# A change to a kernel

A Trainium2 kernel in Tile for eight cores. Each change is traced through the code before it is run; then its result is given, and at the end why.

## The inputs

From the reference program:

~~~python
kernel_name = 'mk_seq_postln_d1_jaxref_r2_72dee5'
_drawn_inputs = setup_float32
def setup_float32(seed: int=0):
    np.random.seed(seed)
    _w = jnp.asarray
    def _L0_attn_setup():
        import jax, jax.numpy as jnp
        import numpy as np
        D_MODEL = 512
        NUM_HEADS = 16
        B, S = (1, 2048)
        key = jax.random.key(0)
        kx, kq, kk, kv, ko = jax.random.split(key, 5)
        std = (1.0 / D_MODEL) ** 0.5
        def trunc(k):
            return std * jax.random.truncated_normal(k, -3.0, 3.0, (D_MODEL, D_MODEL), dtype=jnp.float32)
        return {'x': jax.random.normal(kx, (B, S, D_MODEL), dtype=jnp.float32), 'W_Q': trunc(kq), 'W_K': trunc(kk), 'W_V': trunc(kv), 'W_O': trunc(ko)}
    _L0_attn_in = _L0_attn_setup()
    def _L0_ffn_setup():
        import jax, jax.numpy as jnp
        import numpy as np
        B, S, D, E = (2, 1024, 512, 8)
        key = jax.random.key(0)
        ks = jax.random.split(key, 5)
        x = jax.random.normal(ks[0], (B, S, D), dtype=jnp.float32)
        router_w = jax.random.normal(ks[1], (E, D), dtype=jnp.float32) * 0.02
        router_b = jnp.zeros((E,), dtype=jnp.float32)
        expert_w = jax.random.normal(ks[2], (E, D, D), dtype=jnp.float32) * 0.02
        expert_b = jnp.zeros((E, D), dtype=jnp.float32)
        return {'x': x, 'router_w': router_w, 'router_b': router_b, 'expert_w': expert_w, 'expert_b': expert_b}
    _L0_ffn_in = _L0_ffn_setup()
    _d = {'L0_attn_x': _L0_attn_in['x'], 'L0_attn_W_Q': _L0_attn_in['W_Q'], 'L0_attn_W_K': _L0_attn_in['W_K'], 'L0_attn_W_V': _L0_attn_in['W_V'], 'L0_attn_W_O': _L0_attn_in['W_O'], 'L0_ffn_router_w': _L0_ffn_in['router_w'], 'L0_ffn_router_b': _L0_ffn_in['router_b'], 'L0_ffn_expert_w': _L0_ffn_in['expert_w'], 'L0_ffn_expert_b': _L0_ffn_in['expert_b']}
    _x0 = _d['L0_attn_x']
    _d['L0_attn_x'] = jax.random.normal(jax.random.fold_in(jax.random.key(0), 1), (8, 1024, 512), dtype=_x0.dtype)
    del _x0
    return _d
def setup_float32(seed=0):
    import zlib
    import numpy as np
    out = dict(_drawn_inputs(seed))
    spreads = {'L0_ffn_router_b': (0.0, 0.1), 'L0_ffn_expert_b': (0.0, 0.347)}
    factors = {}
    for name, (base, spread) in spreads.items():
        noise = np.random.default_rng([zlib.crc32(name.encode()), seed]).standard_normal(out[name].shape)
        drawn = base * np.exp(spread * noise) if base else spread * noise
        out[name] = jnp.asarray(drawn.astype(out[name].dtype))
    for name, factor in factors.items():
        out[name] = (out[name] * factor).astype(out[name].dtype)
    return out
def setup_inputs():
    return {k: jnp.asarray(v).astype(jnp.bfloat16) for k, v in setup_float32(0).items()}
~~~

## The kernel

This version passes the check below.

~~~python
from collections import deque
from contextlib import ExitStack
from concourse import mybir
import concourse.bass as bass
from concourse.libnrt import ArmIdentity
from concourse.replica_groups import get_dma_mask_from_physical
ALL = ("core_a", "core_b", "hbm")
def input_shard_spec():
    return {
        "L0_attn_x": (ALL, None, None),
        "L0_ffn_expert_w": (ALL, None, None),
    }
GROUPS = [(0, 1, 2, 3), (4, 5, 6)]
GOF = {t: g for g, ts in enumerate(GROUPS) for t in ts}
NGS = [len(ts) + 7 for ts in GROUPS]
NG = max(NGS)
PER = [2.4, 1.4, 1.4, 1.8, 1.8]
BLOCKS = [(0, 256), (256, 256), (512, 256), (768, 128), (896, 128)]
BY_LOGICAL = {a.logical: a for a in (ArmIdentity(k, n=128) for k in range(128))}
def mask_to_0(arm, r):
    base = arm.logical - arm.logical % 8
    return get_dma_mask_from_physical(int(BY_LOGICAL[base + r]), int(BY_LOGICAL[base]))
def kernel(tc, ins, outs):
    nc = tc.nc
    bf = mybir.dt.bfloat16
    f32 = mybir.dt.float32
    ACT = mybir.ActivationFunctionType
    ALU = mybir.AluOpType
    AX = mybir.AxisListType
    out = outs[0]
    x = ins["L0_attn_x"].rearrange("b s d -> (b s) d")
    W = [ins["L0_attn_W_" + c] for c in "QKVO"]
    rw, rb = ins["L0_ffn_router_w"], ins["L0_ffn_router_b"]
    ew, eb = ins["L0_ffn_expert_w"], ins["L0_ffn_expert_b"]
    NT = 8
    groups = [list(range(8))]
    with ExitStack() as st:
        cst = st.enter_context(tc.sbuf_pool(name="cst", bufs=1))
        wk = st.enter_context(tc.sbuf_pool(name="wk", bufs=2))
        xgp = st.enter_context(tc.sbuf_pool(name="xgp", bufs=1))
        pp = st.enter_context(tc.sbuf_pool(name="pp", bufs=3))
        ps_s = st.enter_context(tc.psum_pool(name="ps_s", bufs=5))
        ps_m = st.enter_context(tc.psum_pool(name="ps_m", bufs=3))
        dr = st.enter_context(tc.tile_pool(name="dr", bufs=1, space=bass.MemoryType.DRAM))
        ident = cst.tile([128, 128], bf, name="ident")
        ones = cst.tile([128, 128], bf, name="ones")
        desc = cst.tile([128, 8], f32, name="desc")
        mhalf = cst.tile([128, 1], f32, name="mhalf")
        i32 = mybir.dt.int32
        trii = cst.tile([128, 128], bf, name="trii")
        tri = cst.tile([128, 128], bf, name="tri")
        thr = cst.tile([128, 8, 4], f32, name="thr")
        low = cst.tile([128, 8, 8], f32, name="low")
        tix = cst.tile([128, NG, 8], f32, name="tix")
        ohall = cst.tile([128, NT, 8], bf, name="ohall")
        wall = cst.tile([128, NT], f32, name="wall")
        ohpad = cst.tile([128, 2, 128], bf, name="ohpad")
        ebp = cst.tile([128, 512], bf, name="ebp")
        rbb = cst.tile([128, 8], bf, name="rbb")
        xn = cst.tile([128, NT, 512], bf, name="xn")
        wn = cst.tile([128, 4, 4, 512], bf, name="wn")
        en = cst.tile([128, 4, 512], bf, name="en")
        xv = x.rearrange("(t p) d -> p t d", p=128)
        def wv(i):
            return W[i].rearrange("(t p) d -> p t d", p=128)
        nc.sync.dma_start(out=xn[:, 0:2], in_=xv[:, 0:2])
        nc.scalar.dma_start(out=wn[:, 0], in_=wv(0))
        nc.sync.dma_start(out=wn[:, 1], in_=wv(1))
        nc.scalar.dma_start(out=wn[:, 2], in_=wv(2))
        nc.sync.dma_start(out=xn[:, 2:NT], in_=xv[:, 2:NT])
        nc.sync.dma_start(out=wn[:, 3], in_=wv(3))
        nc.sync.dma_start(out=en[:], in_=ew[0].rearrange("(t p) d -> p t d", p=128))
        rwn = cst.tile([8, 512], bf, name="rwn")
        nc.sync.dma_start(out=rwn[:], in_=rw[:, :])
        nc.vector.memset(ebp[:], 0.0)
        nc.sync.dma_start(out=ebp[0:8, :], in_=eb[:, :])
        nc.sync.dma_start(out=rbb[:], in_=rb[:].unsqueeze(0).to_broadcast([128, 8]))
        zer = cst.tile([128, 512], bf, name="zer")
        nc.vector.memset(zer[:], 0.0)
        nc.vector.memset(ones[:], 1.0)
        nc.vector.memset(mhalf[:], -0.5)
        nc.gpsimd.affine_select(out=ident[:], in_=ones[:], pattern=[[-1, 128]], compare_op=ALU.is_equal, fill=0.0, base=0, channel_multiplier=1)
        nc.vector.memset(ohpad[:], 0.0)
        nc.gpsimd.affine_select(out=tri[:], in_=ones[:], pattern=[[1, 128]], compare_op=ALU.is_gt, fill=0.0, base=0, channel_multiplier=-1)
        nc.gpsimd.affine_select(out=trii[:], in_=ones[:], pattern=[[1, 128]], compare_op=ALU.is_ge, fill=0.0, base=0, channel_multiplier=-1)
        nc.vector.memset(low[:], 1.0)
        nc.gpsimd.affine_select(out=low[:], in_=low[:], pattern=[[1, 8], [-1, 8]], compare_op=ALU.is_gt, fill=0.0, base=0, channel_multiplier=0)
        nc.gpsimd.iota(thr[:], pattern=[[0, 8], [128, 4]], base=0, channel_multiplier=0, allow_small_or_imprecise_dtypes=True)
        nc.gpsimd.iota(tix[:], pattern=[[1, NG], [0, 8]], base=0, channel_multiplier=0, allow_small_or_imprecise_dtypes=True)
        nc.gpsimd.iota(desc[:], pattern=[[-1, 8]], base=8, channel_multiplier=0, allow_small_or_imprecise_dtypes=True)
        xT = cst.tile([128, 4, 1024], bf, name="xT")
        wT = cst.tile([128, 4, 4, 512], bf, name="wT")
        eT = cst.tile([128, 4, 512], bf, name="eT")
        eTall = cst.tile([128, 8, 2048], bf, name="eTall")
        rwT = cst.tile([128, 4, 8], bf, name="rwT")
        QK = cst.tile([128, 4, 2, 1024], bf, name="QK")
        V = cst.tile([128, NT, 16, 33], bf, name="V")
        nc.vector.memset(V[:, :, :, 32:33], 1.0)
        rcall = cst.tile([128, NT, 16], f32, name="rcall")
        x1 = cst.tile([128, NT, 512], bf, name="x1")
        gat = [dr.tile([8, 128, 512], bf, name=f"gat{t}")[:].rearrange("r p f -> p r f") for t in range(3)]
        gat += [wn[:, 0:2].rearrange("p a b f -> p (a b) f"), wn[:, 2:4].rearrange("p a b f -> p (a b) f")]
        gat += [cst.tile([128, 8, 512], bf, name=f"gat{t}")[:] for t in range(5, 8)]
        xs = [dr.tile([n * 128, 512], bf, name=f"xs{g}") for g, n in enumerate(NGS)]
        ys = [dr.tile([n * 128, 512], bf, name=f"ys{g}") for g, n in enumerate(NGS)]
        yg = xn
        sloti = cst.tile([128, NT], i32, name="sloti")
        tei = [cst.tile([128, n], i32, name=f"tei{g}") for g, n in enumerate(NGS)]
        evac = [0]
        def copy_alt(o, i):
            evac[0] += 1
            if evac[0] % 2:
                nc.vector.tensor_copy(o, i)
            else:
                nc.scalar.copy(o, i)
        def transpose4(dst, srcs, cp):
            p = ps_m.tile([128, 4, 128], bf, name="tp", tag="m")
            for j, s in enumerate(srcs):
                nc.tensor.transpose(p[:, j], s, ident[:])
            cp(dst, p[:])
        def do_xT(t, cp):
            transpose4(xT[:, :, t * 128:(t + 1) * 128], [xn[:, t, c * 128:(c + 1) * 128] for c in range(4)], cp)
        def do_wT(i, c, cp):
            transpose4(wT[:, i, c].rearrange("p (t o) -> p t o", t=4), [wn[:, i, t, c * 128:(c + 1) * 128] for t in range(4)], cp)
        def do_qk(hg, t0, n, cp):
            for i0 in range(0, n, 256):
                pq = ps_m.tile([128, 2, 256], f32, name="pq", tag="m")
                ts = slice(t0 + i0, t0 + i0 + 256)
                for i in range(2):
                    for c in range(4):
                        nc.tensor.matmul(pq[:, i], wT[:, i, c, hg * 128:(hg + 1) * 128], xT[:, c, ts], start=c == 0, stop=c == 3)
                cp(QK[:, hg, :, ts], pq[:])
        def do_v(t, cp):
            pv = ps_m.tile([128, 512], f32, name="pv", tag="m")
            for c in range(4):
                nc.tensor.matmul(pv[:], xT[:, c, t * 128:(t + 1) * 128], wT[:, 2, c], start=c == 0, stop=c == 3)
            cp(V[:, t, :, 0:32], pv[:].rearrange("p (h d) -> p h d", h=16))
        vcp = nc.vector.tensor_copy
        st.enter_context(tc.manual_schedule(engines={mybir.EngineType.PE, mybir.EngineType.SP}))
        for t in range(2):
            do_xT(t, copy_alt)
        for i in range(2):
            for c in range(4):
                do_wT(i, c, copy_alt)
        for hg in range(4):
            do_qk(hg, 0, 256, vcp)
        for c in range(4):
            do_wT(2, c, copy_alt)
        for t in range(2):
            do_v(t, vcp)
        with tc.collective(replica_groups=groups, shared_outs=[eTall[:]] + gat, sems=NT + 1) as cc:
            def expert_bcast():
                inc = cc.remote_dma_broadcast_einops(eTall[:], eT[:].rearrange("p c o -> p (c o)"), remote_sem=cc.sems[NT], repeat="R p f -> S p R f")
                cc.wait_inc(cc.sems[NT], inc, acquire=[eTall[:]])
            def do_eT(c):
                transpose4(eT[:, c].rearrange("p (t o) -> p t o", t=4), [en[:, t, c * 128:(c + 1) * 128] for t in range(4)], vcp)
            def do_rwT():
                p = ps_m.tile([128, 4, 8], bf, name="tpr", tag="m")
                for c in range(4):
                    nc.tensor.transpose(p[:, c], rwn[:, c * 128:(c + 1) * 128], ident[0:8, 0:8])
                vcp(rwT[:], p[:])
            def layernorm(dst, h):
                st6 = wk.tile([128, 6], f32, name="st6")
                mv = wk.tile([128, 2], f32, name="mv")
                rs = wk.tile([128, 1], f32, name="rs")
                nc.vector.bn_stats(st6[:], h)
                nc.vector.bn_aggr(mv[:], st6[:])
                nc.vector.tensor_scalar_add(rs[:], mv[:, 1:2], 1e-5)
                nc.gpsimd.tensor_tensor(rs[:], rs[:], mhalf[:], op=ALU.pow)
                nc.vector.tensor_scalar(dst, h, mv[:, 0:1], rs[:], op0=ALU.subtract, op1=ALU.mult)
            yns = {}
            state = {"tail": False}
            def post_yT(t):
                yT = wk.tile([128, 4, 128], bf, name="yT")
                transpose4(yT[:], [yns[t][:, c * 128:(c + 1) * 128] for c in range(4)], vcp)
                state[t] = dict(yT=yT)
            def post_o(t):
                yT = state[t]["yT"]
                po = ps_m.tile([128, 512], f32, name="po", tag="m")
                for c in range(4):
                    nc.tensor.matmul(po[:], yT[:, c], wT[:, 3, c], start=c == 0, stop=c == 3)
                h = wk.tile([128, 512], f32, name="h")
                nc.vector.tensor_add(h[:], po[:], xn[:, t])
                layernorm(x1[:, t], h[:])
            def post_x1T(t):
                x1T = wk.tile([128, 4, 128], bf, name="x1T", bufs=3)
                transpose4(x1T[:], [x1[:, t, c * 128:(c + 1) * 128] for c in range(4)], vcp)
                state[t]["x1T"] = x1T
            def post_router(t):
                x1T = state[t]["x1T"]
                pl = ps_m.tile([128, 8], f32, name="pl", tag="m")
                for c in range(4):
                    nc.tensor.matmul(pl[:], x1T[:, c], rwT[:, c], start=c == 0, stop=c == 3)
                lg = wk.tile([128, 8], f32, name="lg")
                lmax = wk.tile([128, 1], f32, name="lmax")
                nlm = wk.tile([128, 1], f32, name="nlm")
                ex = wk.tile([128, 8], f32, name="ex")
                sm = wk.tile([128, 1], f32, name="sm")
                oh = wk.tile([128, 8], f32, name="oh", bufs=3)
                m2 = wk.tile([128, 1], f32, name="m2")
                nc.vector.tensor_add(lg[:], pl[:], rbb[:])
                nc.vector.reduce_max(lmax[:], lg[:], axis=AX.X)
                nc.vector.tensor_scalar_mul(nlm[:], lmax[:], -1.0)
                nc.scalar.activation(ex[:], lg[:], ACT.Exp, bias=nlm[:], accum_out=sm[:])
                nc.vector.scalar_tensor_tensor(oh[:], lg[:], lmax[:], desc[:], op0=ALU.is_ge, op1=ALU.mult)
                nc.vector.reduce_max(m2[:], oh[:], axis=AX.X)
                if t in GOF:
                    nc.vector.tensor_scalar(ohall[:, t], oh[:], m2[:], None, op0=ALU.is_equal)
                else:
                    nc.vector.tensor_scalar(oh[:], oh[:], m2[:], None, op0=ALU.is_equal)
                nc.vector.reciprocal(wall[:, t:t + 1], sm[:])
                state[t].update(oh=oh)
            def post_ohT(t):
                op = ohpad[:, t % 2]
                nc.vector.tensor_copy(op[:, 0:8], ohall[:, t] if t in GOF else state[t]["oh"][:])
                pt = ps_m.tile([128, 128], bf, name="pt", tag="m")
                nc.tensor.transpose(pt[:], op, ident[:])
                ohT = wk.tile([128, 128], bf, name="ohT", bufs=7)
                vcp(ohT[:], pt[:])
                state[t]["ohT"] = ohT
            def post_bias(t):
                ohT = state[t]["ohT"]
                acc = wk.tile([128, 512], f32, name="acc")
                pb = ps_m.tile([128, 512], f32, name="pb", tag="m")
                nc.tensor.matmul(pb[:], ohT[:], ebp[:], start=True, stop=True)
                if t in GOF:
                    nc.vector.tensor_add(acc[:], pb[:], yg[:, t])
                else:
                    vcp(acc[:], pb[:])
                state[t]["acc"] = acc
            def post_expert(t, e):
                x1T, acc, oh = state[t]["x1T"], state[t]["acc"], state[t]["oh"]
                pe = ps_s.tile([128, 512], f32, name="s") if t == 7 else ps_m.tile([128, 512], f32, name="pe", tag="m")
                for c in range(4):
                    nc.tensor.matmul(pe[:], x1T[:, c], eTall[:, e, c * 512:(c + 1) * 512], start=c == 0, stop=c == 3)
                nc.vector.scalar_tensor_tensor(acc[:], pe[:], oh[:, e:e + 1], acc[:], op0=ALU.mult, op1=ALU.add)
            def post_final(t):
                ot = wk.tile([128, 512], bf, name="ot")
                h2 = wk.tile([128, 512], f32, name="h")
                nc.vector.scalar_tensor_tensor(h2[:], state[t]["acc"][:], wall[:, t:t + 1], x1[:, t], op0=ALU.mult, op1=ALU.add)
                layernorm(ot[:], h2[:])
                for arm in tc.SwitchCoreId([mybir.EngineType.Pool], n=128):
                    r = arm.logical % 8
                    if r == 0:
                        cc.wait_inc(cc.sems[t], sum(mask_to_0(arm, k).bit_count() for k in range(1, 8)), acquire=[gat[t][:, 1:8]])
                    else:
                        to = BY_LOGICAL[arm.logical - r]
                        cc.remote_dma(gat[t][:, r], ot[:], remote_sem=cc.sems[t], pid=to.pa.pnc, routing_id=arm.pa.rid, dma_engine_mask=mask_to_0(arm, r))
                state["ot", t] = ot
            def post_store(t):
                for arm in tc.SwitchCoreId([mybir.EngineType.SP], n=128):
                    if arm.logical % 8 == 0:
                        nc.sync.dma_start(out=out[0, t * 128:t * 128 + 128, :], in_=state["ot", t][:])
                        nc.sync.dma_start(out=out[1:8, t * 128:t * 128 + 128, :].rearrange("r p f -> p r f"), in_=gat[t][:, 1:8])
            def dispatch(g):
                ts = GROUPS[g]
                n, ng = len(ts), NGS[g]
                a, b = ts[0], ts[-1] + 1
                cum = ps_m.tile([128, n + 1, 8], f32, name="cum", tag="m")
                for t in range(n + 1):
                    if t < n:
                        nc.tensor.matmul(cum[:, t], tri[:], ohall[:, a + t], start=t == 0, stop=True, skip_group_check=True)
                    for u in range(t):
                        nc.tensor.matmul(cum[:, t], ones[:], ohall[:, a + u], start=False, stop=t == n and u == n - 1, skip_group_check=True)
                cnt = wk.tile([128, 8, 4], f32, name="cnt", bufs=1)
                T = wk.tile([128, 8], f32, name="T", bufs=1)
                S8 = wk.tile([128, 8, 8], f32, name="S8", bufs=1)
                S = wk.tile([128, 8], f32, name="S", bufs=1)
                En = wk.tile([128, 8], f32, name="En", bufs=1)
                S128 = wk.tile([128, 8], f32, name="S128", bufs=1)
                sl = wk.tile([128, 4, 8], f32, name="sl", bufs=1)
                slot = wk.tile([128, 4], f32, name="slot", bufs=1)
                ti = wk.tile([128, NG, 8], f32, name="ti", bufs=1)
                te = wk.tile([128, NG], f32, name="te", bufs=1)
                nc.vector.tensor_tensor(cnt[:], cum[:, n].unsqueeze(2).to_broadcast([128, 8, 4]), thr[:], op=ALU.is_gt)
                nc.vector.tensor_reduce(T[:], cnt[:], axis=AX.X, op=ALU.add)
                nc.vector.tensor_tensor(S8[:], T[:].unsqueeze(1).to_broadcast([128, 8, 8]), low[:], op=ALU.mult)
                nc.vector.tensor_reduce(S[:], S8[:], axis=AX.X, op=ALU.add)
                nc.vector.tensor_scalar_mul(S128[:], S[:], 128.0)
                nc.vector.tensor_tensor(sl[:, 0:n], cum[:, 0:n], S128[:].unsqueeze(1).to_broadcast([128, n, 8]), op=ALU.add)
                nc.vector.tensor_tensor(sl[:, 0:n], sl[:, 0:n], ohall[:, a:b], op=ALU.mult)
                nc.vector.tensor_reduce(slot[:, 0:n], sl[:, 0:n], axis=AX.X, op=ALU.add)
                nc.vector.tensor_copy(sloti[:, a:b], slot[:, 0:n])
                sc = []
                for t in ts:
                    i = nc.gpsimd.indirect_dma_start(out=xs[g][:, :], out_offset=bass.IndirectOffsetOnAxis(ap=sloti[:, t:t + 1], axis=0), in_=x1[:, t], in_offset=None)
                    for k in sc:
                        tc.declare_no_dep(i.ins, k.ins, reason="the scatters write distinct rows")
                    sc.append(i)
                state["sc", g] = sc
                nc.vector.tensor_add(En[:], S[:], T[:])
                nc.vector.tensor_tensor(ti[:, 0:ng], En[:].unsqueeze(1).to_broadcast([128, ng, 8]), tix[:, 0:ng], op=ALU.is_le)
                nc.vector.tensor_reduce(te[:, 0:ng], ti[:, 0:ng], axis=AX.X, op=ALU.add)
                nc.vector.tensor_scalar_min(te[:, 0:ng], te[:, 0:ng], 7.0)
                nc.vector.tensor_copy(tei[g][:], te[:, 0:ng])
            def gload(g):
                xg = xgp.tile([128, NG, 512], bf, name="xg")
                ng = NGS[g]
                ld = nc.sync.dma_start(out=xg[:, 0:ng], in_=xs[g][:, :].rearrange("(i p) d -> p i d", p=128))
                for k in state["sc", g]:
                    tc.add_manual_dep(ld.ins, k.ins.name, mybir.DependencyInfo(mybir.DependencyClass.Sync, mybir.DependencyReason.DATA), reason="reads the scattered rows")
                state["xg", g] = xg
            def gregs(g):
                _, state["regs", g] = nc.values_load_multi_w_load_instructions(
                    tei[g][0:1, :], engines=(mybir.EngineType.PE,), min_val=0, max_val=7,
                    skip_runtime_bounds_check_because="a count of expert ends clamped to 7")
            def gx(g, i):
                xgT = wk.tile([128, 4, 128], bf, name="xgT", bufs=2)
                transpose4(xgT[:], [state["xg", g][:, i, c * 128:(c + 1) * 128] for c in range(4)], vcp)
                state["g", g, i] = xgT
            def gm(g, i):
                xgT = state["g", g, i]
                r = state["regs", g][i]
                pe = ps_m.tile([128, 512], f32, name="pe", tag="m")
                for c in range(4):
                    nc.tensor.matmul(pe[:], xgT[:, c], eTall[:, bass.ds(r, 1), c * 512:(c + 1) * 512].rearrange("p a f -> p (a f)"), start=c == 0, stop=c == 3)
                ysb = wk.tile([128, 512], bf, name="ysb", bufs=3)
                nc.scalar.copy(ysb[:], pe[:])
                nc.scalar.dma_start(out=ys[g][i * 128:(i + 1) * 128, :], in_=ysb[:])
            def combine(g):
                for t in GROUPS[g]:
                    nc.gpsimd.indirect_dma_start(out=yg[:, t], out_offset=None, in_=ys[g][:, :], in_offset=bass.IndirectOffsetOnAxis(ap=sloti[:, t:t + 1], axis=0))
            def zero_xs():
                for g, n in enumerate(NGS):
                    nc.sync.dma_start(out=xs[g][:, :].rearrange("(i p) d -> p i d", p=128), in_=zer[:].unsqueeze(1).to_broadcast([128, n, 512]))
            def item(cost, f, *a):
                return cost, lambda: f(*a)
            def l_proj(q0, nq):
                ts = range(q0 // 128, (q0 + nq) // 128)
                return ([item(0.3, do_xT, t, vcp) for t in ts] + [item(1.05, do_qk, hg, q0, nq, copy_alt if q0 < 768 else vcp) for hg in range(4)]
                        + [item(1.05, do_v, t, vcp) for t in ts])
            def l_post(q0, nq):
                ts = range(q0 // 128, (q0 + nq) // 128)
                return ([item(0.3, post_yT, t) for t in ts] + [item(1.05, post_o, t) for t in ts]
                        + [item(0.3, post_x1T, t) for t in ts] + [item(0.2, post_router, t) for t in ts])
            def l_ohT(q0, nq):
                return [item(0.07, post_ohT, t) for t in range(q0 // 128, (q0 + nq) // 128)]
            def l_group(g):
                r = [item(0.5, gregs, g), item(0, gload, g), item(0.3, gx, g, 0)]
                for i in range(NGS[g]):
                    if i + 1 < NGS[g]:
                        r.append(item(0.3, gx, g, i + 1))
                    r.append(item(1.05, gm, g, i))
                return r
            def l_out(ts):
                r = []
                for t in ts:
                    r.append(item(0.35, post_bias, t))
                    if t not in GOF:
                        r += [item(1.05, post_expert, t, e) for e in range(8)]
                    r.append(item(0, post_final, t))
                    r.append(item(0, post_store, t))
                return r
            def merge(a, b):
                r, i = [], 0
                for k, v in enumerate(b):
                    r.append(v)
                    while i < len(a) and (i + 1) * len(b) <= (k + 1) * len(a):
                        r.append(a[i])
                        i += 1
                return r + a[i:]
            fill = deque()
            lazy = []
            clk = [0.0, 0.0]
            def lazily(delay, items):
                lazy.extend((clk[0] + delay, c, f) for c, f in items)
            def consume(budget):
                while budget > 0:
                    late = next((v for v in lazy if v[0] <= clk[0]), None)
                    if late and (clk[1] < 0 or not fill):
                        lazy.remove(late)
                        _, c, f = late
                        clk[1] += c
                    elif fill:
                        c, f = fill.popleft()
                        clk[1] = -0.7
                    else:
                        return
                    f()
                    budget -= c
                    clk[0] += c
            def start(g):
                dispatch(g)
                lazily(12, l_group(g) + [item(0, finish, g)])
            def finish(g):
                combine(g)
                lazily(8, l_out(GROUPS[g]))
            def av(q0, nq, hg, yp, kts, Ps, last):
                nkt, nqt = (q0 + nq) // 128, nq // 128
                for i, kt in enumerate(kts):
                    o0 = max(0, kt * 128 - q0)
                    for h in range(4):
                        for a in range(o0 // 128, nqt):
                            nc.tensor.matmul(yp[:, a, h], Ps[:, h, i * nq + a * 128 - o0:i * nq + a * 128 - o0 + 128], V[:, kt, hg * 4 + h],
                                             start=kt == 0 and h == 0 and a == 0, stop=kt == nkt - 1 or (a == 0 and nqt == 2 and kt == nkt - 2), skip_group_check=True)
                if last:
                    t0 = q0 // 128
                    rc = rcall[:, t0:t0 + nqt, hg * 4:hg * 4 + 4].unsqueeze(3)
                    nc.vector.reciprocal(rc, yp[:, :, :, 32:33])
                    for a in range(nqt):
                        nc.vector.tensor_tensor(yns[t0 + a][:, hg * 128:(hg + 1) * 128].rearrange("p (h d) -> p h d", h=4), yp[:, a, :, 0:32],
                                                rcall[:, t0 + a, hg * 4:hg * 4 + 4].unsqueeze(2).to_broadcast([128, 4, 32]), op=ALU.mult)
            pend = None
            for bi, (q0, nq) in enumerate(BLOCKS):
                kpu = 512 // nq
                nkt = (q0 + nq) // 128
                nqt = nq // 128
                if bi == 0:
                    fill.extend(l_proj(256, 256) + [item(0.3, do_wT, 3, c, vcp) for c in range(4)] + [item(0.3, do_rwT), item(0, zero_xs)])
                elif bi < 3:
                    fill.extend(l_proj(256 * (bi + 1), 256))
                def after_first(bi=bi):
                    posts, ohTs = l_post(*BLOCKS[bi - 1]), l_ohT(*BLOCKS[bi - 1])
                    if bi == 1:
                        fresh = merge(posts, list(fill)) + ohTs + [item(0.3, do_eT, c) for c in range(4)] + [item(0, expert_bcast)]
                    elif bi == 2:
                        fresh = merge(posts + [item(0.5, start, 0)], list(fill)) + ohTs
                    elif bi == 3:
                        fresh = posts + ohTs
                    else:
                        fresh = posts + [item(0.5, start, 1)] + ohTs
                    fill.clear()
                    fill.extend(fresh)
                per = PER[bi]
                for a in range(nqt):
                    yns[q0 // 128 + a] = wk.tile([128, 512], bf, name="yn", bufs=4)
                for hg in range(4):
                    yp = None
                    for k0 in range(0, nkt, kpu):
                        kts = list(range(k0, min(nkt, k0 + kpu)))
                        ss = []
                        for h in range(4):
                            s = ps_s.tile([128, 512], f32, name="s")
                            ss.append(s)
                        n = 0
                        for i, kt in enumerate(kts):
                            o0 = max(0, kt * 128 - q0)
                            n = i * nq + nq - o0
                            for h in range(4):
                                r = h * 32
                                nc.tensor.matmul(ss[h][:, i * nq:n], QK[r:r + 32, hg, 1, kt * 128:(kt + 1) * 128],
                                                 QK[r:r + 32, hg, 0, q0 + o0:q0 + nq], start=True, stop=True, tile_position=(r, 0))
                        Ps = pp.tile([128, 4, 512], bf, name="P")
                        for h in range(4):
                            nc.scalar.activation(Ps[:, h, 0:n], ss[h][:, 0:n], ACT.Exp, scale=float(32 ** -0.5))
                        for i, kt in enumerate(kts):
                            if kt * 128 >= q0:
                                v = Ps[:, :, i * nq:i * nq + 128]
                                if i == 1 and nq == 256:
                                    nc.gpsimd.affine_select(out=v, in_=v, pattern=[[0, 4], [1, 128]], compare_op=ALU.is_ge, fill=0.0, base=0, channel_multiplier=-1)
                                else:
                                    nc.vector.tensor_tensor(v, v, trii[:].unsqueeze(1).to_broadcast([128, 4, 128]), op=ALU.mult)
                        clk[0] += 1.0
                        consume(per)
                        if pend is not None:
                            av(*pend)
                        if bi and hg == 0 and k0 == 0:
                            after_first()
                        if yp is None:
                            yp = ps_m.tile([128, nqt, 4, 33], f32, name="yp", tag="m")
                        pend = (q0, nq, hg, yp, kts, Ps, kts[-1] == nkt - 1)
                while bi < 4 and fill:
                    consume(0.1)
            av(*pend)
            state["tail"] = True
            fill.extend(l_post(*BLOCKS[4]) + l_ohT(*BLOCKS[4]) + [item(0, lambda: lazily(0, l_out((7,))))])
            while fill or lazy:
                c = clk[0]
                consume(1.0)
                clk[0] = max(clk[0], c + 1.0)
~~~

## The check

Each version is built for the chip and then run in the instruction-level simulator with its race detector on. The run must end, and the outputs must be finite and agree with the reference within bounds. A version can fail by a data race, a semaphore race, a deadlock, NaN or inf, wrong values, a read of memory that it has not written, or a refusal by the build. The simulator fills memory that was never written with NaN and refuses most reads of bytes that still belong to an earlier tile. Tile gives a tile its slot at its first write; tiles of one tag take their slots in the order in which the code first writes them, while other ready work may be reordered; a deadlock over slots is found when the kernel is built.

## Change 1, to the kernel above

~~~diff
--- before.py
+++ after.py
@@ -14,7 +14,7 @@
 GOF = {t: g for g, ts in enumerate(GROUPS) for t in ts}
 NGS = [len(ts) + 7 for ts in GROUPS]
 NG = max(NGS)
-PER = [2.4, 1.4, 1.4, 1.8, 1.8]
+PER = [2.4, 1.4, 1.4, 1.2, 1.3]
 BLOCKS = [(0, 256), (256, 256), (512, 256), (768, 128), (896, 128)]
 BY_LOGICAL = {a.logical: a for a in (ArmIdentity(k, n=128) for k in range(128))}
 def mask_to_0(arm, r):
~~~

### Trace

1. The diff has one hunk: `PER[3]` goes 1.8 to 1.2 and `PER[4]` 1.8 to 1.3. `PER` reaches only `consume(per)`. No shape, operand, bank or semaphore count changes. What moves is the order in which `fill` and `lazy` closures are emitted. PE and SP are under `tc.manual_schedule`, so on those engines this order is the issue order. Tags whose lifetimes cross closures can be affected, among them `m`, `acc`, `x1T`, `oh`, `ohT` (bufs=7), `xg`, `xgT`.

2. Clock up to block 3, unaffected by the diff. Steps per block are 4, 8, 12, 8, 8. Blocks 0 and 1 drain: 4+8.4=12.4, then 12.4+8+11.94=32.34. In block 2, step 1 takes 0.3, 0.3, 1.05, giving 34.99. The merged list then uses 2.4, 2.4, 2.4, 1.55 in steps 2–5, giving 47.74. Step 6 takes a router (0.2) and runs `start(0)` at 48.94, so `lazily(12, l_group(g) ...)` ripens at 60.94. Two `post_ohT` follow (49.58), and six idle steps end the block at 55.58.

3. Block 3 at 1.2. Step 1: 56.58. Posts of tiles 4 and 5 enter `fill`. Step 2 takes 0.3, 0.3, 1.05: 59.23. Step 3 takes 1.05 and `gregs`: 61.78. Step 4: `gload`, gx0, an x1T, gx1, gm0: 64.73. Steps 5–7 each take one fill item, a gx and a gm: 67.38, 69.93, 72.48. Step 8: ohT(4), gx5, gm4: 74.90. The drain takes ohT(5) and gx6: 75.27. Group 0 has 11 tiles, so gm5 to gm10 remain.

4. Block 4 at 1.3. Step 1: gm5, gx7: 77.62. `fill` becomes yT6, o6, x1T6, router6, `start(1)`, ohT6. Step 2: yT6, gm6 (79.97). Step 3: o6, gx8 (82.32). Step 4: gm7, x1T6 (84.67). Step 5: gx9, gm8 (87.02). Step 6: router6, gx10, gm9 (89.57). Step 7: `start(1)` at 90.57, ripe at 102.57, then gm10 (92.12). Step 8: ohT6 (93.19), then `finish(0)` runs, and `lazily(8, l_out(GROUPS[g]))` ripens at 101.19.

5. Tail. `fill` gets the posts of tile 7, ohT(7) and the lambda `lazily(0, l_out((7,)))`. First pass: yT7 and o7, 94.54. Second pass: x1T7, router7, `post_ohT(7)`, then the lambda at 95.11. Its items are ripe at once; group 1 (102.57) and `l_out` of group 0 (101.19) are not. So `post_bias(7)` is emitted next, before any `post_bias(0)`.

6. Does that order fit the slots? `ohT = wk.tile([128, 128], bf, name="ohT", bufs=7)` is written once per tile, in order 0 to 7. Its only reader is `nc.tensor.matmul(pb[:], ohT[:], ebp[:], ...)` in `post_bias`. With no `post_bias` issued, tiles 0–6 hold all seven slots. The eighth write, `vcp(ohT[:], pt[:])` for tile 7, needs one of them released, and every release depends on a `post_bias(t)` matmul with t in 0–6. All of those stand later than `post_bias(7)` on PE, whose order is fixed; `post_bias(7)` needs ohT(7). This is a cycle: PE waits for the copy, the copy for a slot, the slot for a later PE instruction.

7. Could the constants in steps 2–5 mislead? The 1.8 values serve as a test. Block 3 then ends at 80.37 with gm8 emitted. Block 4 step 1 emits gx10, gm9, gm10 (83.77), and step 2 runs `finish(0)` at 85.07, ripe at 93.07. Step 2 ends at 86.62, step 3 at 88.19 with `fill` empty, and five idle increments reach 93.19 in step 8. `post_bias(0)` is therefore emitted there, before the tail, and ohT slot 0 is freed. The old version clears the limit narrowly. In the new one, ripening at 101.19 against a request at 95.11 misses by about six units, beyond any rounding.

8. Remaining places. Group 0 still precedes group 1 in `lazy`, so `xg` (bufs=1) and `xgT` are used in order. `x1T` and `oh` of tile 7 are the last of their tags and earlier readers are emitted before. `acc` would start with tile 7, but the stall comes first. Space and operands are unchanged.

9. Ranking: the `ohT` cycle is fixed by the emitted PE order, so it holds on every schedule. Nothing else found competes with it. The forecast is that the build reports a deadlock over slots at the eighth `ohT`.

Verdict before the run: it deadlocks (chance of passing: 3 in 100).

### Result

The version deadlocked.

~~~text
concourse.bass_interp.DeadlockException: Deadlock detected!
Tile ohT_2776 (needed by I-2777, InstTensorCopy from kernel.py::219) is waiting for a slot of tag 'ohT' (without tag= or offset=, a tile's tag is its name) of pool 'wk' (bufs=7); all of that tag's slots are held by ohT_1419, ohT_1424, ohT_2135, ohT_2171, ohT_2676, ohT_898, ohT_903.
If the tiles on a line above must be live at the same time, raise bufs= for their tag or give some of them another tag.
Core 0, ins I-2780, InstMatmult from kernel.py::225 deadlocked waiting for instruction I-2777, InstTensorCopy from kernel.py::219 to complete in instruction I-2780
Core 0, ins I-2781, InstTensorCopy from kernel.py::229 deadlocked waiting for instruction I-2780, InstMatmult from kernel.py::225 to complete in instruction I-2781
Core 0, ins I-2783, InstMatmult from kernel.py::235 deadlocked waiting for instruction I-2780, InstMatmult from kernel.py::225 to start in instruction I-2783
Core 0, ins I-2784, InstMatmult from kernel.py::235 deadlocked waiting for instruction I-2783, InstMatmult from kernel.py::235 to start in instruction I-2784
Core 0, ins I-2785, InstMatmult from kernel.py::235 deadlocked waiting for instruction I-2784, InstMatmult from kernel.py::235 to start in instruction I-2785
Core 0, ins I-2787, InstTensorScalarPtr from kernel.py::236 deadlocked waiting for instruction I-2786, InstMatmult from kernel.py::235 to complete in instruction I-2787
Core 0, ins I-2787, InstTensorScalarPtr from kernel.py::236 deadlocked waiting for instruction I-2781, InstTensorCopy from kernel.py::229 to complete in instruction I-2787
Core 0, ins I-2789, InstMatmult from kernel.py::235 deadlocked waiting for instruction I-27
~~~

## Trying a fix

Step 6 found it: ohT_2776, written by copy I-2777, finds all seven ohT slots held, and matmul I-2780 (post_bias for tile 7) waits for that copy, ahead of every releasing matmul. The repair supplies an eighth slot, one per tile, and keeps the new PER.

~~~diff
--- before.py
+++ after.py
@@ -216,5 +216,5 @@
                 pt = ps_m.tile([128, 128], bf, name="pt", tag="m")
                 nc.tensor.transpose(pt[:], op, ident[:])
-                ohT = wk.tile([128, 128], bf, name="ohT", bufs=7)
+                ohT = wk.tile([128, 128], bf, name="ohT", bufs=8)
                 vcp(ohT[:], pt[:])
                 state[t]["ohT"] = ohT
~~~

Eight tiles and eight slots leave no ohT write waiting. The cost is 256 bytes per partition on about 205 of 208 KiB. The risk is acc, with two slots: tile 7 holds one while tiles 0 to 3 pass through the other. Tile 2 keeps it across group 1, which writes no acc, and its release needs no later matmul. SP stores before gload(1) need only earlier PE work, so a pass is likely. Chance of passing: 88 in 100.

The patched version passed the check.

The pass confirms that the eighth slot removes the cycle and that the new `PER` values can stay; it was not run on a chip. The patch cures the fault for the check. It adds no order and gives up no overlap, only 256 bytes per partition. The run prints no clock or byte totals, so the forecast's figures rest on the code. The two `acc` slots sufficed, and no other place needs mending.

## Why change 1 failed

The rule, from the check's text, is that a tile's first write waits for a slot of its tag; on PE, `manual_schedule` keeps the order of emission. The passing kernel had the same `bufs=7` and was protected only by its pacing: group 0's outputs were due at 93.07, so `post_bias(0)` was emitted at 93.19, in block 4's last step, before the eighth `ohT` was asked for.

On a chip. The build stops while the instructions are being ordered, so no program exists and nothing reaches a chip.

The trace in hindsight. The forecast was right, with the right cause. Step 6 decided it: seven slots, one reader, and every releasing matmul behind `post_bias(7)` on PE. Steps 2 to 5 supplied the order, and a recount of the clock gives the same values: 48.94, 75.27, 93.19, 101.19 and 95.11. Step 7's recount of the passing kernel also agrees: 80.37, 85.07, 93.07, 93.19. Step 8 left `acc` open because the stall came first; the patched version ran past that stall and passed with its two slots.

To carry over. When a pacing constant changes the order in which closures are emitted onto a manually scheduled engine, replay the clock and compare, at each write of a tag, the tiles of that tag not yet released by reads emitted earlier with `bufs=`. A write that finds no slot only waits; it is a deadlock where the release it waits for stands behind an instruction that needs that write, directly or through others, as every releasing matmul here stands behind `post_bias(7)`.
